# A change to a kernel

A Trainium2 kernel in raw Bass. Each change is traced through the code before it is run; then its result is given, and at the end why.

## The inputs

From the reference program:

~~~python
kernel_name = 'mk_macaron_d2_jaxref_r8_16f5ef'
~~~

The reference program's inputs, by name, type and shape:

~~~text
L0_attn_x: float32 [2, 2048, 128]
L0_attn_ln_w: float32 [128]
L0_attn_ln_b: float32 [128]
L0_attn_in_proj_w: float32 [772, 128]
L0_attn_conv_w: float32 [512, 4]
L0_attn_conv_b: float32 [512]
L0_attn_dt_bias: float32 [4]
L0_attn_A_log: float32 [4]
L0_attn_D: float32 [4]
L0_attn_norm_w: float32 [256]
L0_attn_out_proj_w: float32 [128, 256]
L0_ffn_weight: float32 [128, 128]
L0_ffn_gate_w: float32 [8, 128]
L0_ffn_lora_U: float32 [8, 16, 128]
L0_ffn_lora_V: float32 [8, 128, 16]
L1_attn_Wq: float32 [128, 128]
L1_attn_bq: float32 [128]
L1_attn_Wk: float32 [128, 128]
L1_attn_bk: float32 [128]
L1_attn_Wv: float32 [128, 128]
L1_attn_bv: float32 [128]
L1_attn_Wp: float32 [128, 128]
L1_attn_bp: float32 [128]
L1_ffn_gate_w: float32 [8, 128]
L1_ffn_experts_gate_up: float32 [8, 352, 128]
L1_ffn_experts_down: float32 [8, 128, 176]
L1_ffn_shared_gate_w: float32 [352, 128]
L1_ffn_shared_up_w: float32 [352, 128]
L1_ffn_shared_down_w: float32 [128, 352]
L1_ffn_shared_expert_gate_w: float32 [1, 128]
~~~

## The kernel

This version passes the check below. Parts that the changes do not touch are left out, as marked.

~~~python
from contextlib import ExitStack
from itertools import accumulate
import numpy as np
import concourse.bass as bass
import concourse.mybir as mybir
from concourse.alu_op_type import AluOpType as ALU
ACT = mybir.ActivationFunctionType
F32 = mybir.dt.float32
BF16 = mybir.dt.bfloat16
U32 = mybir.dt.uint32
I32 = mybir.dt.int32
AX = mybir.AxisListType
P = 128
BATCH, SEQ, DM = 2, 2048, 128
TILES_PER_BLOCK = 4
T4 = range(TILES_PER_BLOCK)
BT = TILES_PER_BLOCK * P
NBLK = BATCH * SEQ // BT
BLK_PER_BATCH = SEQ // BT
E0, RANK = 8, 16
UG = E0 * RANK + E0
HEADS, HDIM, DSTATE, DCONV = 4, 64, 128, 4
DINNER = HEADS * HDIM
XBC_CHUNKS = (DINNER + 2 * DSTATE) // P
# ... lines 25 to 30 stand in the diff
SCH = 3
SCW = -(-ISHARED // (2 * SCH)) * 2
GATES = E1 + 1
GB = 2
NGROUP = NBLK // GB
NT = GB * TILES_PER_BLOCK
# ... lines 37 to 46 left out
PROJ_W = (XBC_CHUNKS * P, DINNER + HEADS, XBC_CHUNKS * DCONV, XBC_CHUNKS, 1, 1)
SCAN_W = (HEADS, HEADS, HEADS, DINNER // P, DINNER // P * DM, P, P)
GATES_W = (E1, GATES, E1 * E1, NT, MAXT, SCH * SCW, SCH * SCW, SCH * DM)
ATTN_W = (AHEADS, QKV, QKV, DM, DM)
EPS = 1e-5
ATANH = [2.0 / (2 * k + 1) for k in range(8)]
STEP = 26.1
# ... lines 54 to 59 stand in the diff
SORTED_AT = 10.8
PAIR_AT = 25.3
PACE = 3.12
COMBINED_AT = 14.9
KV_AT = 73.0
SECOND_AT = [189.0, 216.0, 233.0, 282.0, 336.0, 338.0, 462.0, 452.0]
# ... lines 66 to 71 stand in the diff
SECOND = [FIRST[7] + t for t in SECOND_AT]
GATED = [t + GATED_AT for t in FINISH] + [t + GATED_AGAIN_AT for t in SECOND]
SORTED = [GATED[GB * g + GB - 1] + SORTED_AT for g in range(ROUNDS * NGROUP)]
PAIR = [[SORTED[g] + PAIR_AT + PACE * k for k in range(PAIRS)] for g in range(ROUNDS * NGROUP)]
COMBINED = [PAIR[i // GB][-1] + COMBINED_AT + 10.0 * (i % GB) for i in range(ROUNDS * NBLK)]
# ... lines 77 to 86 stand in the diff
sx0 sx1 sx2 sx3 e_tr e_xT e_gu e_silu e_h e_trh e_hT e_down e_y sy0 sy1 sy2 sy3 gather0 gather1 c_add store
k_var k_rstd k_shift k_xn k_turn k_xT k_qkv k_bias k_sub k_exp k_k k_q k_ctx k_ctxsum k_cm
# ... lines 89 to 101 left out
    def up(self, name, by=1, late=None):
        self.step[name] = by
        self.times[name].append(self.now + (late or (self.late if by == 1 else TRANSFER)))
        return self.sems[name], by
# ... lines 106 to 130 left out
    def wait_ge(self, name, value):
        if value > self.seen.get(name, 0):
            self.seen[name] = value
            assert self.signals.when(name, value) is not None or name == "const", (name, value)
            self.engine.wait_ge(self.signals.sems[name], value)
class Bank:
    def __init__(self, tile):
        self.tile, self.freed = tile, ("const", 0)
class Two:
    def __init__(self, tile, banks):
        self.tile, self.banks = tile, banks
    def frees(self, name, value):
        for bank in self.banks:
            bank.freed = (name, value)
class Banks:
    def __init__(self, psum, signals):
        self.psum, self.signals, self.held = psum, signals, {}
        self.banks = [Bank(psum[:, n, :]) for n in range(8)]
    def free(self, n, begin=0.0):
        freed = [self.signals.when(*k.freed) for k in self.banks]
        spans = [(freed[k:k + n], k) for k in range(9 - n)]
        return sorted((max(*span, begin), -k if n == 1 else k) for span, k in spans if None not in span)
    def take(self, key):
        self.held[key] = self.banks[-self.free(1, self.signals.since)[0][1]]
        return self.held[key]
# ... lines 156 to 159 left out
    def tile(self, *key):
        return self.held[key].tile
# ... lines 162 to 164 left out
        before = {}
# ... lines 166 to 195 left out
        self.piece, self.before, self.done = piece, before, -1
# ... lines 197 to 205 left out
        self.banks = [(1 if name == "bank" else 2, n) for name, n in needs if name in ("bank", "two")]
# ... lines 207 to 225 left out
def build(nc, d, out):
    with ExitStack() as ctx:
        def sb(name, shape, dt=F32):
            return ctx.enter_context(nc.sbuf_tensor(name, shape, dt))
        def ring(name, shape, n=2, dt=F32):
            return [sb(f"{name}{i}", shape, dt) for i in range(n)]
        def turned(tiles):
            return [t[:, :, :].rearrange("p j c -> p (j c)") for t in tiles]
        S = Signals({name: ctx.enter_context(nc.semaphore(name)) for name in SEMAPHORES})
        xs = sb("xs", [P, NBLK * TILES_PER_BLOCK, DM])
        ones = sb("ones", [P, P])
# ... lines 237 to 243 left out
        w_ffn0 = sb("w_ffn0", [P, sum(FFN0_W)])
        ident, w0, ug0, v0 = views(w_ffn0, *FFN0_W)
        w_proj = sb("w_proj", [P, sum(PROJ_W)])
        xbc_w, zdt_w, conv_w, conv_b, ln_w, ln_b = views(w_proj, *PROJ_W)
        conv_w = rows_of(conv_w, XBC_CHUNKS)
        w_scan = sb("w_scan", [P, sum(SCAN_W)])
        dt_bias, a_log, d_skip, norm_w, out_w, tri_incl, tri_strict = views(w_scan, *SCAN_W)
        out_w = rows_of(out_w, DINNER // P)
        w_gates = sb("w_gates", [P, sum(GATES_W)])
        first_key, gate1, below, tile_start, slot_tile, sg_w, su_w, sd_w = views(w_gates, *GATES_W)
        below, sd_w = rows_of(below, E1), rows_of(sd_w, SCH)
        w_attn = sb("w_attn", [P, sum(ATTN_W)])
        head_mask, qkv_w, qkv_b, p_w, p_b = views(w_attn, *ATTN_W)
        a_exp = sb("a_exp", [P, HEADS])
        gu_w = sb("gu_w", [P, E1 * 2 * IEXP])
        d_w = sb("d_w", [IHALF, E1 * 2 * DM])
        banks = Banks(ctx.enter_context(nc.psum_tensor("psum", [P, 8, 512], F32)), S)
        LNW = 4 * 6 + 4 * 2 + 4 + 4 + 4
        f0_ln = ring("f0_ln", [P, LNW])
        f0_xn = ring("f0_xn", [P, 4, DM])
        f0_xT = turned(f0_xn)
        f0_ex = ring("f0_ex", [P, 2, 2, E0])
        f0_gg = ring("f0_gg", [P, 2, 2, E0])
        f0_mx = ring("f0_mx", [P, 3, 2, 2])
# ... lines 268 to 275 stand in the diff
        m_g = ring("m_g", [P, 4, DINNER])
        m_dt = ring("m_dt", [P, 11, 4 * HEADS])
        m_ex = ring("m_ex", [P, 3, 4 * HEADS])
        m_rs = ring("m_rs", [P, 3, 4])
        m_seg = ring("m_seg", [P, HEADS, P])
        m_et = m_seg
        m_ch = ring("m_ch", [P, 10 * P], CHUNKS)
# ... lines 283 to 311 left out
        k_xT = turned(k_xn)
        k_qkv = ring("k_qkv", [P, 4, VW])
        k_st = sb("k_st", [P, 3, 4 * 2 * AHEADS])
# ... lines 315 to 320 stand in the diff
        o_oT = turned(o_o)
        sorted_x = [nc.dram_tensor(f"sorted_x{i}", [MAXT * P, DM], F32, kind="Internal").ap() for i in range(2)]
        sorted_y = [nc.dram_tensor(f"sorted_y{i}", [MAXT * P, DM], F32, kind="Internal").ap() for i in range(2)]
        x_tiles = d["x"].rearrange("(t p) c -> p t c", p=P)
# ... lines 325 to 332 left out
        def per_head(ap):
            return ap.unsqueeze(2).broadcast_to([P, HEADS, HDIM])
# ... lines 335 to 337 left out
        def m_ln_parts(t):
            two = lambda a: t[:, a:a + 8].rearrange("p (k j) -> p k j", k=2)
# ... lines 340 to 345 stand in the diff
                on.wait_ge("const", 3)
                for _ in range(int(S.filled - FILLED * late / FILLER)):
                    e.matmul(bank.tile[:, 0:P], ones[:, :], ones[:, :], start=True, stop=True)
                S.filled = 0
# ... lines 350 to 353 left out
            def ffn0(i):
                T, _, b = FFN0[i]
                s = i % 2
                yield T + 4.0, 0.43, ("bank", 1), ("w_ffn0", 16), ("f0_xn", i + 1)
                bank = banks.take(("f0_x", i))
                on.wait_ge(*bank.freed)
                keep_busy(bank)
                on.wait_ge("w_ffn0", 16)
                on.wait_ge("f0_xn", i + 1)
                transposes(bank, lambda j: f0_xn[s][:, j, :]).then_inc(*S.up("f0_turn"))
                bank.freed = ("f0_xT", i + 1)
                yield T + 5.5, 0.93, ("two", 1), ("f0_xT", i + 1)
                two = banks.take_two(("f0_ug", i))
                on.wait_ge(*two.banks[0].freed)
                on.wait_ge(*two.banks[1].freed)
                keep_busy(two.banks[1])
                on.wait_ge("f0_xT", i + 1)
                for j in T4:
                    last = e.matmul(two.banks[j // 2].tile[:, (j % 2) * UG:(j % 2 + 1) * UG], f0_xT[s][:, j * P:(j + 1) * P],
                                    ug0[:, :], start=True, stop=True)
                last.then_inc(*S.up("f0_ug"))
                two.frees("f0_tg", i + 1)
                yield T + 10.0, 0.44, ("bank", 1), ("f0_tg", i + 1)
                bank = banks.take(("f0_tg", i))
                on.wait_ge(*bank.freed)
                keep_busy(bank)
                on.wait_ge("f0_tg", i + 1)
                transposes(bank, lambda j: f0_tg[s][:, j, :]).then_inc(*S.up("f0_tgT"))
                bank.freed = ("f0_tT", i + 1)
                yield T + 11.5, 1.78, ("bank", 1), ("f0_tT", i + 1)
                bank = banks.take(("f0_out", i))
                on.wait_ge(*bank.freed)
                keep_busy(bank)
                on.wait_ge("f0_tT", i + 1)
                for j in T4:
                    o = bank.tile[:, j * P:(j + 1) * P]
                    e.matmul(o, f0_xT[s][:, j * P:(j + 1) * P], w0[:, :], start=True, stop=False)
                    last = e.matmul(o, f0_tT[s][:, j * P:(j + 1) * P], v0[:, :], start=False, stop=True)
                last.then_inc(*S.up("f0_out"))
                bank.freed = ("f0_res", i + 1)
                yield None
            def mamba(b):
                T, s, first = MAMBA[b], b % 2, b % BLK_PER_BATCH == 0
                xT, cv, dtt = m_xT[s], m_cv[s], m_dt[s]
                dt3 = dtt[:, :, :].rearrange("p k (j h) -> p k j h", h=HEADS)
                yield T + 8.0, 0.44, ("bank", 1), ("m_xn", b + 1)
                bank = banks.take(("m_x", b))
                on.wait_ge(*bank.freed)
                keep_busy(bank)
                on.wait_ge("m_xn", b + 1)
                transposes(bank, lambda j: m_xb[s][:, j, :]).then_inc(*S.up("m_turn"))
                bank.freed = ("m_xT", b + 1)
                for j in T4:
                    yield T + 9.5 + j * 0.6, 0.43, ("bank", 1), ("m_z", 4 * b + j), ("w_proj", 16), ("m_xT", b + 1), ("m_out", b - 1), ("m_gated", 4 * b - 4)
                    bank = banks.take(("m_z", 4 * b + j))
                    on.wait_ge(*bank.freed)
                    keep_busy(bank)
                    on.wait_ge("w_proj", 16)
                    on.wait_ge("m_xT", b + 1)
# ... lines 413 to 425 stand in the diff
                keep_busy(bank)
                on.wait_ge("w_scan", 16)
                on.wait_ge("const", 3)
                on.wait_ge("m_dta", b + 1)
                n = 4 * HEADS
                e.matmul(bank.tile[:, 0:n], tri_incl[:, :], dtt[:, 9, :], start=True, stop=True)
                e.matmul(bank.tile[:, n:2 * n], tri_strict[:, :], dtt[:, 9, :], start=True, stop=True)
                e.matmul(bank.tile[:, 2 * n:3 * n], ones[:, :], dtt[:, 9, :],
                         start=True, stop=True).then_inc(*S.up("m_sums"))
                bank.freed = ("m_exps", b + 1)
                yield None
            def chunk(b, j):
                s, first = b % 2, b % BLK_PER_BATCH == 0
                cv = m_cv[s]
# ... lines 440 to 455 stand in the diff
                bank = banks.take(("m_D", k))
                on.wait_ge(*bank.freed)
                on.wait_ge("m_seg", k + 1)
                e.matmul(bank.tile[:, :], tri_strict[:, :], m_seg[k % 2][:, :, :].rearrange("p h t -> p (h t)"),
                         start=True, stop=True).then_inc(*S.up("m_D"))
                bank.freed = ("m_decay", k + 1)
                yield t + 4.0, 0.43, ("bank", 1), ("m_xds", k + 1)
# ... lines 463 to 465 left out
                on.wait_ge("m_xds", k + 1)
                e.matmul(bank.tile[:, 0:DINNER], ch[:, 2 * P:3 * P], ch[:, 6 * P:8 * P],
                         start=True, stop=True).then_inc(*S.up("m_S"))
# ... lines 469 to 478 left out
                on.wait_ge("m_M", k + 1)
                on.wait_ge("m_xdt", k + 1)
# ... lines 481 to 484 left out
                last.then_inc(*S.up("m_Y"))
                bank.freed = ("m_y", k + 1)
                yield None
            def finish(b):
                T, s = FINISH[b], b % 2
                for c in range(DINNER // P):
# ... lines 491 to 494 left out
                    on.wait_ge("m_gated", 4 * b + 4)
# ... lines 496 to 506 left out
                last.then_inc(*S.up("m_out"))
                bank.freed = ("m_res", b + 1)
                yield None
            def gates(i):
# ... lines 511 to 523 left out
                on.wait_ge("w_gates", 16)
# ... lines 525 to 555 left out
            def sort(g):
# ... lines 557 to 561 left out
                on.wait_ge("const", 8)
# ... lines 563 to 568 left out
            def experts(g, t):
# ... lines 570 to 579 left out
                on.wait_ge("w_experts", 16 * 2)
# ... lines 581 to 611 left out
            def attn_kv(b):
# ... lines 613 to 620 left out
                for j in T4:
# ... lines 622 to 625 left out
                    on.wait_ge("w_attn", 16)
# ... lines 627 to 634 left out
                on.wait_ge("const", 8)
# ... lines 636 to 642 left out
            def attn_out(b):
# ... lines 644 to 650 left out
                transposes(bank, lambda j: a_q[b % BLK_PER_BATCH][:, j, :]).then_inc(*S.up("o_turn"))
# ... lines 652 to 658 left out
                on.wait_ge("k_cm", b // BLK_PER_BATCH + 1)
# ... lines 660 to 687 left out
        def vector_program(e, on):
# ... lines 689 to 709 left out
                _, mv, _, rstd, shifted = ln_parts(t)
                e.scalar_tensor_tensor(shifted, mv[:, :, 0], -1.0, rstd, ALU.mult, ALU.mult).then_inc(*S.up(done))
# ... lines 712 to 722 stand in the diff
                on.wait_ge("f0_rstd", i + 1)
                shift(f0_ln[s], "f0_shift")
                yield T + 6.6, 0.4, ("f0_ug", i + 1)
                ex, mx, sm, rs, gg = f0_ex[s], f0_mx[s][:, 0, :, :], f0_mx[s][:, 1, :, :], f0_mx[s][:, 2, :, :], f0_gg[s]
                ug = banks.tile("f0_ug", i)[:, :, 0:2 * UG].rearrange("p k (j c) -> p k j c", c=UG)
                logits = ug[:, :, :, E0 * RANK:]
                wide = lambda ap: ap.unsqueeze(3).broadcast_to([P, 2, 2, E0])
                on.wait_ge("f0_ug", i + 1)
                own(e.tensor_reduce(mx, logits, AX.X, ALU.max))
                settled()
                e.tensor_tensor(ex[:, :, :, :], logits, wide(mx), ALU.subtract).then_inc(*S.up("f0_sub"))
                yield T + 7.5, 1.4, ("f0_exp", i + 1), ("f0_out", i - 1)
                on.wait_ge("f0_exp", i + 1)
                own(e.tensor_reduce(sm, ex[:, :, :, :], AX.X, ALU.add))
                settled()
                own(e.reciprocal(rs, sm))
                settled()
                own(e.scalar_tensor_tensor(gg[:, :, :, :], ex[:, :, :, :], 1.0 / RANK, wide(rs), ALU.mult, ALU.mult))
                settled()
                on.wait_ge("f0_out", i - 1)
                for k in range(2):
                    last = e.tensor_tensor(f0_tg[s][:, 2 * k:2 * k + 2, :].rearrange("p j (e r) -> p j e r", r=RANK),
                                           ug[:, k, :, 0:E0 * RANK].rearrange("p j (e r) -> p j e r", r=RANK),
                                           gg[:, k, :, :].unsqueeze(3).broadcast_to([P, 2, E0, RANK]), ALU.mult)
                last.then_inc(*S.up("f0_tg"))
                yield T + 13.0, 0.68, ("f0_out", i + 1)
                on.wait_ge("f0_out", i + 1)
                e.scalar_tensor_tensor(x, banks.tile("f0_out", i)[:, :].rearrange("p (j c) -> p j c", c=DM), 0.5, x,
                                       ALU.mult, ALU.add).then_inc(*S.up("f0_res"))
                yield None
            def mamba(b):
                T, s, first, x = MAMBA[b], b % 2, b % BLK_PER_BATCH == 0, blk(b)
                dtt, cv, g, ex = m_dt[s], m_cv[s], m_g[s], m_ex[s]
# ... lines 756 to 767 left out
                e.tensor_scalar(grown, rstd[:, 0, :], 1.0, None, ALU.add).then_inc(*S.up("m_shift"))
                for j in T4:
                    yield T + 11.0 + 0.6 * j, 0.16, ("m_dtraw", 4 * b + j), ("m_silu_z", 4 * b + j + 1), ("m_gated", 4 * b - 4), ("w_scan", 16)
                    on.wait_ge("w_scan", 16)
                    on.wait_ge("m_gated", 4 * b - 4)
# ... lines 773 to 797 left out
                own(e.scalar_tensor_tensor(row(8), row(0), 0.0, row(7), ALU.max, ALU.add))
                settled()
# ... lines 800 to 809 stand in the diff
                        v = e.scalar_tensor_tensor(cv[:, c, :], pre[:, tap:tap + BT], conv_w[:, c, tap:tap + 1], cv[:, c, :],
                                                   ALU.mult, ALU.add)
                        if tap < HALO - 1:
                            own(v)
                            settled()
                    v.then_inc(*S.up("m_conv"))
# ... lines 816 to 819 left out
            def chunk(b, j):
# ... lines 821 to 827 left out
                on.wait_ge("m_G", k + 1)
                e.tensor_tensor(gm, banks.tile("m_G", k)[:, 0:P], tri_incl[:, :], ALU.mult).then_inc(*S.up("m_gm"))
                yield t + 2.5, 0.82, ("m_decay", k + 1), ("m_gm", k + 1)
                on.wait_ge("m_decay", k + 1)
                on.wait_ge("m_gm", k + 1)
                e.tensor_tensor(et[:, :, :], et[:, :, :], gm.unsqueeze(1).broadcast_to([P, HEADS, P]),
                                ALU.mult).then_inc(*S.up("m_M"))
                yield t + 5.0, 0.42, ("m_S", k + 1), ("m_Y", k - 1), ("m_stateq", carried(k + 1))
                on.wait_ge("m_S", k + 1)
                on.wait_ge("m_Y", k - 1)
                if first and j == 0:
                    on.wait_ge("m_stateq", carried(k))
                    e.tensor_copy(new[:, :], banks.tile("m_S", k)[:, 0:DINNER]).then_inc(*S.up("m_state"))
                else:
                    on.wait_ge("m_stateq", carried(k + 1))
                    e.tensor_tensor(new[:, :], state_q[:, :], banks.tile("m_S", k)[:, 0:DINNER],
                                    ALU.add).then_inc(*S.up("m_state"))
                yield t + 6.0, 1.27, ("m_Y", k + 1), ("m_dx", k + 1)
                ybank = banks.tile("m_Y", k)
                on.wait_ge("m_Y", k + 1)
                on.wait_ge("m_dx", k + 1)
# ... lines 849 to 857 left out
            def finish(b):
                T, s, x = FINISH[b], b % 2, blk(b)
                yield T + 5.0, 1.15, ("m_out", b + 1), ("m_rrms", b + 1), ("m_sum", b + 1)
                on.wait_ge("m_out", b + 1)
# ... lines 862 to 864 left out
                    last = e.scalar_tensor_tensor(x[:, j, :], banks.tile("m_out", b)[:, j * P:(j + 1) * P],
                                                  m_rs[s][:, 2, j:j + 1], x[:, j, :], ALU.mult, ALU.add)
                last.then_inc(*S.up("m_res"))
                yield None
            def gates(i):
# ... lines 870 to 887 left out
                most, first, again = (g_s[s][:, k, :] for k in range(3))
# ... lines 889 to 892 left out
                on.wait_ge("w_gates", 16)
# ... lines 894 to 948 left out
            def sort(g):
# ... lines 950 to 955 left out
                on.wait_ge("const", 8)
# ... lines 957 to 1039 left out
            def attn_kv(b):
# ... lines 1041 to 1050 left out
                on.wait_ge("w_attn", 16)
# ... lines 1052 to 1076 left out
                on.wait_ge("o_addq", b - BLK_PER_BATCH + 1)
                on.wait_ge("o_turn", b - BLK_PER_BATCH + 1)
# ... lines 1079 to 1116 left out
            on.wait_ge("const", 1)
# ... lines 1118 to 1123 left out
        def scalar_program(e, on):
            def normalise(dst, src, t, done):
                _, _, _, rstd, shifted = ln_parts(t)
                for j in T4:
                    last = e.activation(dst[:, j, :], src[:, j, :], ACT.Identity, scale=rstd[:, j:j + 1],
                                        bias=shifted[:, j:j + 1])
                last.then_inc(*S.up(done))
            def copy(dst, src, done):
                e.activation(dst, src, ACT.Copy).then_inc(*S.up(done))
            def ffn0(i):
                T, _, b = FFN0[i]
                s = i % 2
                yield T + 3.0, 1.65, ("f0_shift", i + 1), ("f0_out", i - 1)
                on.wait_ge("f0_shift", i + 1)
                on.wait_ge("f0_out", i - 1)
                normalise(f0_xn[s], blk(b), f0_ln[s], "f0_xn")
                yield T + 4.7, 0.6, ("f0_turn", i + 1)
                on.wait_ge("f0_turn", i + 1)
                copy(f0_xT[s][:, :], banks.tile("f0_x", i)[:, :], "f0_xT")
                yield T + 7.2, 0.23, "exp", ("f0_sub", i + 1)
                on.wait_ge("f0_sub", i + 1)
                ex = f0_ex[s][:, :, :, :]
                e.activation(ex, ex, ACT.Exp).then_inc(*S.up("f0_exp"))
                yield T + 10.7, 0.6, ("f0_tgT", i + 1)
                on.wait_ge("f0_tgT", i + 1)
                copy(f0_tT[s][:, :], banks.tile("f0_tg", i)[:, :], "f0_tT")
                yield None
            def mamba(b):
# ... lines 1152 to 1167 stand in the diff
                    yield T + 10.2 + 0.6 * j, 0.38, "silu", ("m_silu_z", 4 * b + j), ("m_z", 4 * b + j + 1), ("m_out", b - 1)
# ... lines 1169 to 1177 stand in the diff
                    on.wait_ge("m_conv", k - 3)
                    on.wait_ge("m_halo_out", k - 3)
                    e.activation(pre[:, HALO:HALO + BT], bank[:, :], ACT.Copy)
                    on.wait_ge("m_Y", 4 * b - 4)
                    e.activation(cv[:, c, :], bank[:, :], ACT.Identity, scale=conv_w[:, c, HALO:HALO + 1],
                                 bias=conv_b[:, c:c + 1]).then_inc(*S.up("m_tap"))
                yield T + 23.2, 0.21, "exp", ("m_sums", b + 1), ("m_y", 4 * b - 4), ("m_stateq", carried(4 * b - 4))
                on.wait_ge("m_sums", b + 1)
                on.wait_ge("m_y", 4 * b - 4)
                on.wait_ge("m_stateq", carried(4 * b - 4))
                e.activation(ex[:, :, :], banks.tile("m_sums", b)[:, 0:12 * HEADS].rearrange("p (k n) -> p k n", k=3),
                             ACT.Exp).then_inc(*S.up("m_exps"))
                yield None
            def residual(b):
# ... lines 1192 to 1195 left out
                for j in T4:
                    last = e.activation(x[:, j, :], x[:, j, :], ACT.Identity, scale=grown[:, j:j + 1],
                                        bias=shifted[:, 0, j:j + 1])
                last.then_inc(*S.up("m_sum"))
                yield None
            def softplus(b):
                dtt = m_dt[b % 2]
                yield MAMBA[b] + 13.6, 0.21, "exp", ("m_neg", b + 1)
# ... lines 1204 to 1212 stand in the diff
            def chunk(b, j):
                s, g = b % 2, m_g[b % 2]
                t, k = CHUNK[b][j], 4 * b + j
                yield t + 1.0, 1.1, "exp", ("m_tr", k + 1), ("m_gated", k + 1 - CHUNKS), ("m_D", k + 1)
                on.wait_ge("m_tr", k + 1)
                on.wait_ge("m_gated", k + 1 - CHUNKS)
                copy(m_ch[k % CHUNKS][:, 0:3 * P], banks.tile("m_tr", k)[:, 0:3 * P], "m_xt")
                on.wait_ge("m_D", k + 1)
                e.activation(m_et[k % 2][:, :, :], banks.tile("m_D", k)[:, :].rearrange("p (h t) -> p h t", h=HEADS),
                             ACT.Exp).then_inc(*S.up("m_decay"))
                yield t + 10.0, 0.4, ("m_gated", k + 1), ("m_rrms", b - 1), ("m_res", b - 1), ("m_sq", k)
                on.wait_ge("m_gated", k + 1)
                on.wait_ge("m_rrms", b - 1)
                on.wait_ge("m_res", b - 1)
# ... lines 1227 to 1229 left out
            def finish(b):
                T, s = FINISH[b], b % 2
                for c in range(DINNER // P):
# ... lines 1233 to 1236 left out
                    e.activation(m_gT[s][:, c, :], banks.tile("m_gT", k)[:, :], ACT.Copy,
                                 scale=norm_w[:, c:c + 1]).then_inc(*S.up("m_gT"))
                yield None
            def gates(i):
# ... lines 1241 to 1257 left out
                e.activation(g_s[s][:, 6, :], logits[:, :, E1], ACT.Exp, scale=-1.0).then_inc(*S.up("g_sgexp"))
                e.activation(g_g[s][:, 0, :], g_g[s][:, 0, :], ACT.Exp).then_inc(*S.up("g_exp"))
                for c in range(SCH):
# ... lines 1261 to 1264 left out
                    e.activation(s_sg[s][0:SCW, c, :], banks.tile("s_gate", k)[0:SCW, :], ACT.Silu).then_inc(*S.up("s_silu"))
                yield None
            def experts(g, t):
# ... lines 1268 to 1276 left out
                e.activation(h, banks.tile("e_gu", k)[:, 0:m, 0:IEXP], ACT.Silu).then_inc(*S.up("e_silu"))
# ... lines 1278 to 1305 left out
            def decays():
                yield MAMBA[0] + 3.5, 0.1, "exp", ("w_scan", 16)
                on.wait_ge("w_scan", 16)
                e.activation(a_exp[:, :], a_log[:, :], ACT.Exp).then_inc(*S.up("a_exp"))
                yield None
            e.dma_start(w_ffn0[:, :], d["w_ffn0"]).then_inc(*S.up("w_ffn0", 16))
# ... lines 1312 to 1318 stand in the diff
                  + [attn_kv(b) for b in range(NBLK)] + [attn_out(b) for b in range(NBLK)])
        def gpsimd_program(e, on):
            def inverse_root(t, done):
                _, _, veps, rstd, _ = ln_parts(t)
                on.wait_ge("const", 1)
                e.tensor_tensor(rstd, veps, neghalf[:, :], ALU.pow).then_inc(*S.up(done))
            def ffn0(i):
                yield FFN0[i][0] + 2.0, 1.02, ("f0_var", i + 1)
                on.wait_ge("f0_var", i + 1)
                inverse_root(f0_ln[i % 2], "f0_rstd")
                yield None
            def mamba(b):
                T, s, first, x = MAMBA[b], b % 2, b % BLK_PER_BATCH == 0, blk(b)
                dtt, ex, g, rs = m_dt[s], m_ex[s], m_g[s], m_rs[s]
                _, veps, rstd, _, _ = m_ln_parts(m_ln[s])
                yield T + 2.0, 1.64, ("m_var", b + 1)
# ... lines 1335 to 1356 stand in the diff
                dtt, ex, g = m_dt[b % 2], m_ex[b % 2], m_g[b % 2]
                t, k = CHUNK[b][j], 4 * b + j
                hj = slice(j * HEADS, (j + 1) * HEADS)
                ch = m_ch[k % CHUNKS]
# ... lines 1361 to 1364 left out
                on.wait_ge("m_Y", k - 1)
                e.tensor_tensor(m_seg[k % 2][:, :, :], tri_incl[:, :].unsqueeze(1).broadcast_to([P, HEADS, P]),
                                dtt[:, 9, hj].unsqueeze(2).broadcast_to([P, HEADS, P]), ALU.mult).then_inc(*S.up("m_seg"))
                yield t + 1.5, 1.73, ("m_xt", k + 1), ("m_gated", k + 1 - CHUNKS), ("m_dtr", b + 1)
                on.wait_ge("m_xt", k + 1)
                on.wait_ge("m_gated", k + 1 - CHUNKS)
                e.tensor_tensor(heads(x_dt), xh, per_head(dtt[:, 8, hj]), ALU.mult).then_inc(*S.up("m_xdt"))
                on.wait_ge("m_dtr", b + 1)
                e.tensor_tensor(heads(x_dtr), xh, per_head(dtt[:, 10, hj]), ALU.mult).then_inc(*S.up("m_xds"))
                e.tensor_tensor(heads(x_d), xh, per_head(d_skip[:, :]), ALU.mult).then_inc(*S.up("m_dx"))
# ... lines 1375 to 1383 left out
                e.tensor_tensor(g[:, j, :], ch[:, 8 * P:10 * P], g[:, j, :], ALU.mult).then_inc(*S.up("m_gated"))
                yield None
            def finish(b):
# ... lines 1387 to 1389 left out
                on.wait_ge("m_res", b - 1)
# ... lines 1391 to 1455 left out
            def attn_out(b):
# ... lines 1457 to 1459 left out
                on.wait_ge("w_attn", 16)
                e.tensor_tensor(x, x, p_b[:, :].unsqueeze(1).broadcast_to([P, 4, DM]), ALU.add).then_inc(*S.up("o_bias"))
                yield T + 6.0, 1.23, ("o_div", b + 1)
                on.wait_ge("o_div", b + 1)
                e.tensor_tensor(o_o[0][:, :, :], o_o[0][:, :, :], a_q[b % BLK_PER_BATCH][:, :, :], ALU.add).then_inc(*S.up("o_addq"))
                yield None
            e.memset(neghalf[:, :], -0.5).then_inc(*S.up("const"))
            e.memset(zero, 0.0).then_inc(*S.up("const"))
            e.memset(ones[:, :], 1.0).then_inc(*S.up("const"))
            e.memset(ones_b[:, :], 1.0)
            for n in range(2):
                e.memset(r_any[n][:, NT * E1:], 0.0).then_inc(*S.up("const"))
                e.memset(k_qkv[n][:, :, QKV:VW], 1.0)
            e.memset(r_before[:, 0, 0:E1], 0.0).then_inc(*S.up("const"))
            e.memset(r_before[:, 1, 0:E1], 0.0).then_inc(*S.up("const"))
            def tri_cast():
                yield MAMBA[0] + 1.0, 0.55, ("w_scan", 16)
# ... lines 1477 to 1484 stand in the diff
                  + [attn_kv(b) for b in range(NBLK)] + [attn_out(b) for b in range(NBLK)])
        def sync_program(e, on):
            def issued(kilobytes):
                S.now += max(0.5, kilobytes / LOADED)
# ... lines 1489 to 1495 stand in the diff
            load_block(0)
# ... lines 1497 to 1502 stand in the diff
            for name, tile, kilobytes in (("gu_w", gu_w, 1408), ("d_w", d_w, 704)):
                issued(kilobytes)
                e.dma_start(tile[:, :], d[name]).then_inc(*S.up("w_experts", 16))
            load("w_attn", w_attn[:, :], 520)
            on.wait_ge("const", 2)
# ... lines 1508 to 1527 left out
            def store(b):
                t = b * TILES_PER_BLOCK
                yield COMBINED[NBLK + b] + 15.0, 0.0, ("c_add", NBLK + b + 1)
                on.wait_ge("c_add", NBLK + b + 1)
                e.dma_start(out_tiles[:, t:t + TILES_PER_BLOCK, :], blk(b)).then_inc(*S.up("store", 16))
# ... lines 1533 to 1539 left out
        Waits(nc.sync, S).wait_ge("store", 16 * NBLK)
def every_row(a):
    return np.broadcast_to(np.asarray(a, np.float32).reshape(1, -1), (P, np.size(a)))
def side_by_side(*arrays):
    return np.concatenate([np.asarray(a, np.float32).reshape(P, -1) for a in arrays], axis=1)
def kernel(**inputs):
# ... lines 1546 to 1549 left out
    conv = DINNER + 2 * DSTATE
# ... lines 1551 to 1555 left out
    u, x1 = np.arange(P), np.arange(E1)
    arrays = {
        "x": i["L0_attn_x"].reshape(-1, DM),
        "w_ffn0": side_by_side(
            np.eye(P), i["L0_ffn_weight"].T,
            np.concatenate([i["L0_ffn_lora_U"].reshape(-1, DM), i["L0_ffn_gate_w"]]).T,
            i["L0_ffn_lora_V"].transpose(0, 2, 1).reshape(-1, DM)),
        "w_proj": side_by_side(
# ... lines 1564 to 1569 stand in the diff
            u[:, None] <= u[None, :], u[:, None] > u[None, :]),
        "w_gates": side_by_side(
            every_row(E1 - x1), np.concatenate([i["L1_ffn_gate_w"], i["L1_ffn_shared_expert_gate_w"]]).T,
            every_row(x1[None, :] < x1[:, None]), every_row(P * np.arange(NT)), every_row(np.arange(MAXT)),
# ... lines 1574 to 1591 left out
~~~

## The check

Each version is built for the chip and then run in the instruction-level simulator with its race detector on. The run must end, and the outputs must be finite and agree with the reference within bounds. A version can fail by a data race, a semaphore race, a deadlock, NaN or inf, wrong values, a read of memory that it has not written, or a refusal by the build. The simulator fills memory that was never written with NaN and refuses most reads of bytes that still belong to an earlier tile. The race detector takes semaphore waits and drains, with what follows from them, as order. Queue order serves between TensorE's matmuls and transposes, except in the row-tile case below; on another engine it does not order a compute instruction's write after an earlier compute instruction's read, whatever the distance. It also counts as data races, when nothing orders them, two engines on one PSUM bank and 32-partition quadrant, reads included; two matmuls from different row tiles of one tiling mode into one bank and quadrant; and two Pool instructions in which different Q7 cores both read or both write the same 16 partitions, the cores being counted from each operand's start partition. A wait on an engine's compute instruction covers its earlier compute instructions. Most reads of SBUF or PSUM bytes last written under another tensor's name are refused, padding included.

## Change 1, to the kernel above

~~~diff
--- before.py
+++ after.py
@@ -25,6 +25,9 @@
 CH_B, CH_C = DINNER // P, DINNER // P + 1
 HALO = DCONV - 1
 CHUNKS = 3
+FOLDED = [(2, 3), ()]
+TAPPED = [tuple(c for c in range(XBC_CHUNKS) if c not in folded) for folded in FOLDED]
+SCALED = tuple(sorted(set(FOLDED[0]) | set(FOLDED[1])))
 E1, IEXP, ISHARED = 8, 176, 352
 TOPK = 2
 IHALF = IEXP // 2
@@ -54,6 +57,8 @@
 MAMBA_AT = 16.9
 CHUNK_AT = 29.6
 GAP = 6.0
+TAP_STEP = 2.2
+FOLD_AT = 13.0
 FINISH_AT = 11.7
 AGAIN = 3.36
 GATED_AT = 17.1
@@ -66,6 +71,8 @@
 GATED_AGAIN_AT = 40.9
 FIRST = [STEP * b for b in range(NBLK)]
 MAMBA = [t + MAMBA_AT for t in FIRST]
+TAPPED_BY = [sum(len(TAPPED[k // BLK_PER_BATCH]) for k in range(b)) for b in range(NBLK + 1)]
+FOLDED_BY = [XBC_CHUNKS * b - n for b, n in enumerate(TAPPED_BY)]
 CHUNK = [[t + CHUNK_AT + GAP * j for j in T4] for t in MAMBA]
 FINISH = [t[3] + FINISH_AT for t in CHUNK]
 FFN0 = sorted([(FIRST[b], 0, b) for b in range(NBLK)] + [(FINISH[b] + AGAIN, 1, b) for b in range(NBLK)])
@@ -77,10 +84,10 @@
 KV = [COMBINED[b] + KV_AT for b in range(4)] + [max(COMBINED[b] + KV_AT, SECOND[b - 4] + 16.0) for b in range(4, NBLK)]
 FFN0_AT = {(again, b): i for i, (_, again, b) in enumerate(FFN0)}
 SEMAPHORES = """
-x0 x1 x2 x3 x4 x5 x6 x7 w_ffn0 w_proj w_scan w_gates w_experts w_attn const a_exp
+x0 x1 x2 x3 x4 w_ffn0 w_proj w_scan w_gates w_experts w_attn const a_exp
 f0_var f0_rstd f0_shift f0_xn f0_turn f0_xT f0_ug f0_sub f0_exp f0_tg f0_tgT f0_tT f0_out f0_res
 m_var m_rstd m_shift m_xn m_sum m_turn m_xT m_z m_silu_z m_dtraw m_neg m_spexp m_dta m_sums m_exps m_dtr
-m_xbc m_tap m_halo_in m_halo_out m_conv m_cv m_seg m_tr m_G m_xt m_gm m_D m_decay m_xdt m_xds m_dx m_M m_S m_Y
+w_taps w_fold m_fold m_cvf m_xbc m_tap m_halo_in m_halo_out m_conv m_cv m_seg m_tr m_G m_xt m_gm m_D m_decay m_xdt m_xds m_dx m_M m_S m_Y
 m_state m_stateq m_y m_gated m_sq m_rrms m_gturn m_gT m_out m_res
 g_var g_rstd g_shift g_xn g_turn g_xT g_logits g_sub g_sgexp g_exp g_any g_weight s_gate s_up s_silu s_h s_down s_res
 r_before r_rank r_free r_slot r_expert zero0 zero1 scatter0 scatter1
@@ -268,8 +275,9 @@
         f0_tg = ring("f0_tg", [P, 4, DM])
         f0_tT = turned(f0_tg)
         m_ln = ring("m_ln", [P, LNW + 4 + 4 + 4 + 4])
-        m_xb = ring("m_xb", [P, 4, DM])
-        m_xT = turned(m_xb)
+        m_xh = ring("m_xh", [P, HALO + BT])
+        m_xb = [t[:, HALO:].rearrange("p (j c) -> p j c", j=4) for t in m_xh]
+        m_xT = [t[:, HALO:] for t in m_xh]
         m_halo = ring("m_halo", [P, XBC_CHUNKS, HALO])
         m_pre = ring("m_pre", [P, HALO + BT], XBC_CHUNKS)
         m_cv = ring("m_cv", [P, XBC_CHUNKS, BT])
@@ -315,6 +323,7 @@
         a_q = ring("a_q", [P, 4, DM], BLK_PER_BATCH)
         a_ctx = ring("a_ctx", [P, DM + 1])
         a_cm = ring("a_cm", [P, DM + AHEADS])
+        fold_w = {c: a_q[n] for n, c in enumerate(SCALED)}
         o_qT = sb("o_qT", [P, BT])
         o_di = ring("o_di", [P, 2, 2, AHEADS])
         o_o = ring("o_o", [P, 4, DM], 1)
@@ -340,6 +349,14 @@
             return t[:, 24:32].rearrange("p (j s) -> p j s", s=2), two(32), two(40), two(48), t[:, 56:60]
         def expert_loads(e):
             return 16 * (e // 4 + 1)
+        def x_loads(b):
+            return 16 if b < 4 else 16 * (NBLK - 4)
+        def kept(b):
+            return list(enumerate(TAPPED[b // BLK_PER_BATCH], TAPPED_BY[b]))
+        def left(b, n):
+            return 0 if b % BLK_PER_BATCH == 0 else TAPPED_BY[b - 1] + n + 1
+        def folded(b):
+            return list(enumerate(FOLDED[b // BLK_PER_BATCH], FOLDED_BY[b]))
         def tensor_program(e, on):
             def keep_busy(bank):
                 late = max(0.0, S.when(*bank.freed) - S.since)
@@ -413,13 +430,24 @@
                     e.matmul(bank.tile[:, 0:DINNER + HEADS], xT[:, j * P:(j + 1) * P], zdt_w[:, :],
                              start=True, stop=True).then_inc(*S.up("m_z"))
                     bank.freed = ("m_dtraw", 4 * b + j + 1)
-                for c in range(XBC_CHUNKS):
-                    yield T + 12.0 + 2.2 * c, 0.86, ("bank", 1), ("m_xbc", 4 * b + c), ("m_Y", 4 * b - 4), ("m_conv", 4 * b + c - 3)
-                    bank = banks.take(("m_xbc", 4 * b + c))
+                for n, (k, c) in enumerate(kept(b)):
+                    yield T + 12.0 + TAP_STEP * n, 0.86, ("bank", 1), ("m_xbc", k), ("m_Y", 4 * b - 4), ("m_conv", k - 3)
+                    bank = banks.take(("m_xbc", k))
                     on.wait_ge(*bank.freed)
                     e.matmul(bank.tile[:, :], xbc_w[:, c * P:(c + 1) * P], xT[:, :],
                              start=True, stop=True).then_inc(*S.up("m_xbc"))
-                    bank.freed = ("m_tap", 4 * b + c + 1)
+                    bank.freed = ("m_tap", k + 1)
+                for n, (k, c) in enumerate(folded(b)):
+                    yield T + FOLD_AT + 3.6 * n, 3.43, ("bank", 1), ("w_fold", len(SCALED)), ("m_fold", k), ("m_cvf", k - 1)
+                    bank = banks.take(("m_fold", k))
+                    on.wait_ge(*bank.freed)
+                    keep_busy(bank)
+                    on.wait_ge("w_fold", len(SCALED))
+                    for tap in range(DCONV):
+                        last = e.matmul(bank.tile[:, :], fold_w[c][:, tap, :], m_xh[s][:, tap:tap + BT],
+                                        start=(tap == 0), stop=(tap == DCONV - 1))
+                    last.then_inc(*S.up("m_fold"))
+                    bank.freed = ("m_cvf", k + 1)
                 yield T + 20.0, 0.66, ("bank", 1), ("m_y", 4 * b - 4), ("w_scan", 16), ("const", 3), ("m_dta", b + 1)
                 bank = banks.take(("m_sums", b))
                 on.wait_ge(*bank.freed)
@@ -440,16 +468,19 @@
                 t, k = CHUNK[b][j], 4 * b + j
                 tok = slice(j * P, (j + 1) * P)
                 ch = m_ch[k % CHUNKS]
-                yield t, 1.4, ("bank", 3), ("m_gated", k + 1 - CHUNKS), ("m_cv", 4 * b + 3), ("m_cv", 4 * b + 4), ("m_seg", k + 1)
+                yield (t, 1.4, ("bank", 3), ("m_gated", k + 1 - CHUNKS), ("m_cv", TAPPED_BY[b + 1]), ("m_cvf", FOLDED_BY[b + 1]),
+                       ("m_seg", k + 1))
                 bank = banks.take(("m_tr", k))
                 on.wait_ge(*bank.freed)
                 keep_busy(bank)
-                on.wait_ge("m_cv", 4 * b + 3)
+                on.wait_ge("m_cv", TAPPED_BY[b + 1] - (CH_C in TAPPED[b // BLK_PER_BATCH]))
+                on.wait_ge("m_cvf", FOLDED_BY[b + 1] - (CH_C in FOLDED[b // BLK_PER_BATCH]))
                 transposes(bank, lambda c: cv[:, c, tok], 3).then_inc(*S.up("m_tr"))
                 bank.freed = ("m_xt", k + 1)
                 bank = banks.take(("m_G", k))
                 on.wait_ge(*bank.freed)
-                on.wait_ge("m_cv", 4 * b + 4)
+                on.wait_ge("m_cv", TAPPED_BY[b + 1])
+                on.wait_ge("m_cvf", FOLDED_BY[b + 1])
                 e.matmul(bank.tile[:, 0:P], cv[:, CH_B, tok], cv[:, CH_C, tok],
                          start=True, stop=True).then_inc(*S.up("m_G"))
                 bank.freed = ("m_gm", k + 1)
@@ -712,11 +743,11 @@
             def ffn0(i):
                 T, again, b = FFN0[i]
                 x, s = blk(b), i % 2
-                yield T, 1.48, ("m_res", b + 1) if again else (f"x{b}", 16), ("f0_xn", i - 1)
+                yield T, 1.48, ("m_res", b + 1) if again else (f"x{min(b, 4)}", x_loads(b)), ("f0_xn", i - 1)
                 if again:
                     on.wait_ge("m_res", b + 1)
                 else:
-                    on.wait_ge(f"x{b}", 16)
+                    on.wait_ge(f"x{min(b, 4)}", x_loads(b))
                 on.wait_ge("f0_xn", i - 1)
                 variances(x, f0_ln[s], "f0_var")
                 yield T + 2.8, 0.2, ("f0_rstd", i + 1)
@@ -800,10 +831,9 @@
                 on.wait_ge("a_exp", 1)
                 e.scalar_tensor_tensor(dt3[:, 9, :, :], dt3[:, 8, :, :], -1.0, a_exp[:, :].unsqueeze(1).broadcast_to([P, 4, HEADS]),
                                        ALU.mult, ALU.mult).then_inc(*S.up("m_dta"))
-                for c in range(XBC_CHUNKS):
-                    k = 4 * b + c
-                    yield T + 15.0 + 2.2 * c, 2.5, ("m_conv", k), ("m_tap", k + 1), ("m_halo_in", k + 1)
-                    pre = m_pre[c]
+                for n, (k, c) in enumerate(kept(b)):
+                    yield T + 15.0 + TAP_STEP * n, 2.5, ("m_conv", k), ("m_tap", k + 1), ("m_halo_in", k + 1)
+                    pre = m_pre[k % 4]
                     on.wait_ge("m_tap", k + 1)
                     on.wait_ge("m_halo_in", k + 1)
                     for tap in range(HALO):
@@ -1152,16 +1182,24 @@
                 T, s, x = MAMBA[b], b % 2, blk(b)
                 dtt, cv, g, ex = m_dt[s], m_cv[s], m_g[s], m_ex[s]
                 _, _, rstd, shifted, _ = m_ln_parts(m_ln[s])
-                yield T + 3.0, 1.65, ("m_shift", b + 1), ("m_xbc", 4 * b - 4)
+                yield T + 3.0, 1.65, ("m_shift", b + 1), ("m_xbc", TAPPED_BY[max(b - 1, 0)]), ("m_fold", FOLDED_BY[max(b - 1, 0)])
                 on.wait_ge("m_shift", b + 1)
-                on.wait_ge("m_xbc", 4 * b - 4)
+                on.wait_ge("m_xbc", TAPPED_BY[max(b - 1, 0)])
+                on.wait_ge("m_fold", FOLDED_BY[max(b - 1, 0)])
                 for j in T4:
                     last = e.activation(m_xb[s][:, j, :], x[:, j, :], ACT.Identity, scale=rstd[:, 1, j:j + 1],
                                         bias=shifted[:, 1, j:j + 1])
                 last.then_inc(*S.up("m_xn"))
-                yield T + 8.7, 0.78, ("w_proj", 16), ("m_turn", b + 1), ("m_out", b - 1)
+                yield (T + 8.7, 1.0, ("w_proj", 16), ("m_turn", b + 1), ("m_out", b - 1), ("const", 3), ("m_fold", FOLDED_BY[b]))
                 on.wait_ge("w_proj", 16)
                 on.wait_ge("m_turn", b + 1)
+                on.wait_ge("m_fold", FOLDED_BY[b])
+                if FOLDED[b // BLK_PER_BATCH] and b % BLK_PER_BATCH == 0:
+                    on.wait_ge("const", 3)
+                    e.activation(m_xh[s][:, 0:HALO], ones[:, 0:HALO], ACT.Copy, scale=0.0)
+                if FOLDED[b // BLK_PER_BATCH] and b % BLK_PER_BATCH < BLK_PER_BATCH - 1:
+                    e.activation(m_xh[1 - s][:, 0:HALO], banks.tile("m_x", b)[:, BT - HALO:], ACT.Identity, scale=ln_w[:, 0:1],
+                                 bias=ln_b[:, 0:1])
                 e.activation(m_xT[s][:, :], banks.tile("m_x", b)[:, :], ACT.Identity, scale=ln_w[:, 0:1],
                              bias=ln_b[:, 0:1]).then_inc(*S.up("m_xT"))
                 for j in T4:
@@ -1169,9 +1207,9 @@
                     on.wait_ge("m_out", b - 1)
                     on.wait_ge("m_z", 4 * b + j + 1)
                     e.activation(g[:, j, :], banks.tile("m_z", 4 * b + j)[:, 0:DINNER], ACT.Silu).then_inc(*S.up("m_silu_z"))
-                for c in range(XBC_CHUNKS):
-                    k, pre = 4 * b + c, m_pre[c]
-                    yield (T + 12.5 + 2.2 * c, 1.3, ("m_tap", k), ("m_xbc", k + 1), ("m_conv", k - 3), ("m_halo_out", k - 3),
+                for n, (k, c) in enumerate(kept(b)):
+                    pre = m_pre[k % 4]
+                    yield (T + 12.5 + TAP_STEP * n, 1.3, ("m_tap", k), ("m_xbc", k + 1), ("m_conv", k - 3), ("m_halo_out", k - 3),
                            ("m_Y", 4 * b - 4))
                     bank = banks.tile("m_xbc", k)
                     on.wait_ge("m_xbc", k + 1)
@@ -1204,9 +1242,16 @@
                 on.wait_ge("m_neg", b + 1)
                 e.activation(dtt[:, 2, :], dtt[:, 1, :], ACT.Exp).then_inc(*S.up("m_spexp"))
                 yield None
-            def conv(b, c):
-                cv, k = m_cv[b % 2], 4 * b + c
-                yield MAMBA[b] + (17.5 + 2.2 * c if c < 3 else 23.0), 0.63, "silu", ("m_conv", k + 1)
+            def folds(b, k, c):
+                cv = m_cv[b % 2]
+                yield MAMBA[b] + 17.0, 0.7, "silu", ("m_fold", k + 1), ("m_Y", 4 * b - 4)
+                on.wait_ge("m_fold", k + 1)
+                on.wait_ge("m_Y", 4 * b - 4)
+                e.activation(cv[:, c, :], banks.tile("m_fold", k)[:, :], ACT.Silu, bias=conv_b[:, c:c + 1]).then_inc(*S.up("m_cvf"))
+                yield None
+            def conv(b, n, k, c):
+                cv = m_cv[b % 2]
+                yield MAMBA[b] + (17.5 + TAP_STEP * n if n < 3 else 23.0), 0.63, "silu", ("m_conv", k + 1)
                 on.wait_ge("m_conv", k + 1)
                 e.activation(cv[:, c, :], cv[:, c, :], ACT.Silu).then_inc(*S.up("m_cv"))
                 yield None
@@ -1312,7 +1357,8 @@
             e.dma_start(w_proj[:, :], d["w_proj"]).then_inc(*S.up("w_proj", 16))
             return ([decays()] + [ffn0(i) for i in range(len(FFN0))] + [mamba(b) for b in range(NBLK)]
                   + [residual(b) for b in range(NBLK)] + [softplus(b) for b in range(NBLK)]
-                  + [conv(b, c) for b in range(NBLK) for c in range(XBC_CHUNKS)]
+                  + [conv(b, n, k, c) for b in range(NBLK) for n, (k, c) in enumerate(kept(b))]
+                  + [folds(b, k, c) for b in range(NBLK) for k, c in folded(b)]
                   + [chunk(b, j) for b in range(NBLK) for j in T4] + [finish(b) for b in range(NBLK)]
                   + [gates(i) for i in range(ROUNDS * NBLK)]
                   + [experts(g, t) for g in range(ROUNDS * NGROUP) for t in range(PAIRS)]
@@ -1335,22 +1381,22 @@
                 on.wait_ge("m_var", b + 1)
                 on.wait_ge("const", 1)
                 e.tensor_tensor(rstd, veps, neghalf[:, :].unsqueeze(1).broadcast_to([P, 2, 4]), ALU.pow).then_inc(*S.up("m_rstd"))
-                for c in range(XBC_CHUNKS):
-                    k, pre = 4 * b + c, m_pre[c]
-                    yield T + 11.5 + 2.2 * c, 0.19, ("m_halo_in", k), ("m_conv", k - 3), ("m_halo_out", k - 3)
+                for n, (k, c) in enumerate(kept(b)):
+                    pre = m_pre[k % 4]
+                    yield T + 11.5 + TAP_STEP * n, 0.19, ("m_halo_in", k), ("m_conv", k - 3), ("m_halo_out", k - 3), ("m_halo_out", left(b, n))
                     on.wait_ge("m_conv", k - 3)
                     on.wait_ge("m_halo_out", k - 3)
+                    on.wait_ge("m_halo_out", left(b, n))
                     if first:
                         e.memset(pre[:, 0:HALO], 0.0).then_inc(*S.up("m_halo_in"))
                     else:
                         e.tensor_copy(pre[:, 0:HALO], m_halo[(b + 1) % 2][:, c, :]).then_inc(*S.up("m_halo_in"))
                 yield None
-            def halo(b, c):
-                k = 4 * b + c
-                yield MAMBA[b] + 14.5 + 2.2 * c, 0.19, ("m_tap", k + 1), ("m_halo_in", k + 1)
+            def halo(b, n, k, c):
+                yield MAMBA[b] + 14.5 + TAP_STEP * n, 0.19, ("m_tap", k + 1), ("m_halo_in", k + 1)
                 on.wait_ge("m_tap", k + 1)
                 on.wait_ge("m_halo_in", k + 1)
-                e.tensor_copy(m_halo[b % 2][:, c, :], m_pre[c][:, BT:BT + HALO]).then_inc(*S.up("m_halo_out"))
+                e.tensor_copy(m_halo[b % 2][:, c, :], m_pre[k % 4][:, BT:BT + HALO]).then_inc(*S.up("m_halo_out"))
                 yield None
             def chunk(b, j):
                 first = b % BLK_PER_BATCH == 0
@@ -1477,8 +1523,17 @@
                 on.wait_ge("w_scan", 16)
                 e.tensor_copy(tri_b[:, :], tri_incl[:, :]).then_inc(*S.up("const"))
                 yield None
-            return ([tri_cast()] + [ffn0(i) for i in range(len(FFN0))] + [mamba(b) for b in range(NBLK)]
-                  + [halo(b, c) for b in range(NBLK) for c in range(XBC_CHUNKS)]
+            def taps():
+                for c in SCALED:
+                    yield MAMBA[0] + 2.0, 1.15, ("w_proj", 16), ("w_taps", 16 * len(SCALED))
+                    on.wait_ge("w_proj", 16)
+                    on.wait_ge("w_taps", 16 * len(SCALED))
+                    e.tensor_tensor(fold_w[c][:, :, :], fold_w[c][:, :, :],
+                                    xbc_w[:, c * P:(c + 1) * P].unsqueeze(1).broadcast_to([P, DCONV, P]),
+                                    ALU.mult).then_inc(*S.up("w_fold"))
+                yield None
+            return ([tri_cast(), taps()] + [ffn0(i) for i in range(len(FFN0))] + [mamba(b) for b in range(NBLK)]
+                  + [halo(b, n, k, c) for b in range(NBLK) for n, (k, c) in enumerate(kept(b))]
                   + [chunk(b, j) for b in range(NBLK) for j in T4] + [finish(b) for b in range(NBLK)]
                   + [gates(i) for i in range(ROUNDS * NBLK)] + [scatter(g) for g in range(ROUNDS * NGROUP)]
                   + [combine(i) for i in range(ROUNDS * NBLK)]
@@ -1489,7 +1544,7 @@
             def load_block(b):
                 t = b * TILES_PER_BLOCK
                 issued(256)
-                e.dma_start(xs[:, t:t + TILES_PER_BLOCK, :], x_tiles[:, t:t + TILES_PER_BLOCK, :]).then_inc(*S.up(f"x{b}", 16))
+                e.dma_start(xs[:, t:t + TILES_PER_BLOCK, :], x_tiles[:, t:t + TILES_PER_BLOCK, :]).then_inc(*S.up(f"x{min(b, 4)}", 16))
             def load(name, tile, kilobytes):
                 issued(kilobytes)
                 e.dma_start(tile, d[name]).then_inc(*S.up(name, 16))
@@ -1497,6 +1552,9 @@
             load_block(1)
             load("w_scan", w_scan[:, :], 270)
             load_block(2)
+            for n, c in enumerate(SCALED):
+                issued(256)
+                e.dma_start(fold_w[c][:, :, :], d["taps"][:, n, :, :]).then_inc(*S.up("w_taps", 16))
             load("w_gates", w_gates[:, :], 610)
             for b in range(3, NBLK):
                 load_block(b)
@@ -1564,6 +1622,8 @@
             in_proj[DINNER:DINNER + conv].T, np.concatenate([in_proj[:DINNER], in_proj[DINNER + conv:]]).T,
             i["L0_attn_conv_w"].reshape(XBC_CHUNKS, P, DCONV).transpose(1, 0, 2),
             i["L0_attn_conv_b"].reshape(XBC_CHUNKS, P).T, i["L0_attn_ln_w"], i["L0_attn_ln_b"]),
+        "taps": every_row(i["L0_attn_conv_w"].reshape(XBC_CHUNKS, P, DCONV)[list(SCALED)].transpose(0, 2, 1)).reshape(
+            P, len(SCALED), DCONV, P),
         "w_scan": side_by_side(
             every_row(i["L0_attn_dt_bias"]), every_row(i["L0_attn_A_log"]), every_row(i["L0_attn_D"]),
             i["L0_attn_norm_w"].reshape(-1, P).T, i["L0_attn_out_proj_w"].T.reshape(-1, P, DM).transpose(1, 0, 2),
~~~

### Trace

1. The diff in order.
 - Constants: `FOLDED`, `TAPPED`, `SCALED`, `TAP_STEP`, `FOLD_AT`, `TAPPED_BY`, `FOLDED_BY`.
 - Semaphores: x5, x6, x7 go; `w_taps`, `w_fold`, `m_fold`, `m_cvf` come.
 - Buffers: `m_xh` [P,515] replaces `m_xb`, with views from column 3; `fold_w` aliases `a_q[0]`, `a_q[1]`.
 - Helpers: `x_loads`, `kept`, `left`, `folded`.
 - TensorE: xbc matmuls counted by `kept`, new fold groups, new chunk waits.
 - VectorE: x waits, taps on `m_pre[k % 4]`.
 - ScalarE: new WAR waits, two halo writes, `folds`, renumbered `conv`.
 - Pool: `halo_in` and `halo` renumbered, `taps()` scales the weights.
 - Sync and host: x4 shared, two tap DMAs, the `taps` array.

2. Counts. XBC_CHUNKS is 4 and CH_C is 3. `TAPPED` = [(0,1),(0,1,2,3)], `SCALED` = (2,3). `TAPPED_BY` = 0,2,4,6,8,12,16,20,24 and `FOLDED_BY` = 0,2,4,6,8,8,8,8,8. `kept(0)` gives (0,0),(1,1); `kept(3)` gives (6,0),(7,1); `kept(4)` gives (8,0)..(11,3); `kept(7)` ends at (23,3). `folded(3)` gives (6,2),(7,3).

3. Can a wait on shared x4 be met by mixed increments? Blocks 4 to 7 add 16 each, 64 in all, and `x_loads(b)` asks for 16*(8-4)=64. Only the full total satisfies it, so partial DMA completions cannot mislead. The same holds for `w_taps`: two DMAs, wait 32. Blocks 0 to 3 keep their own 16.

4. Who writes `fold_w`? Two DMAs fill [128,4,128] from `d["taps"][:, n, :, :]`; Pool waits w_proj 16 and w_taps 32, multiplies by `xbc_w[:, c*P:(c+1)*P]` broadcast over taps, and raises `w_fold` to 2. TensorE waits `w_fold` 2. All operands are in SBUF, so Pool can reach them. The host array has, for each row, conv_w[c*128+q, tap] at [n, tap, q], and the product is therefore w[tap,q]*W[k,q], right as a stationary operand with K on partitions.

5. Fold values. `m_xh[s][:, tap:tap+BT]` at column t+tap holds x at t+tap-3; tap 3 is the current token, matching `conv_w[:, c, HALO:HALO+1]` in the tapped form. The last column is 514, inside 515. `start` is only at tap 0 and `stop` at tap 3, on a bank taken for this group alone, 512 fp32, one full bank. Bias comes in the Silu, the same sum as before. A zero halo gives zero history, as the old memset did.

6. Halo columns 0:3: written before read? Block 0: `ones` times 0.0 to `m_xh[0]`, after const 3; also the last three columns of bank m_x to `m_xh[1]`. Both precede the m_xT increment on ScalarE. Block 1's fold follows its own z matmuls in the same generator, which waited m_xT 2, and that covers block 0's ScalarE writes. Block 2 reads `m_xh[0]`, written during block 1; block 3 reads `m_xh[1]`, written during block 2. Block 3 writes none and block 4 needs none.

7. Can ScalarE overwrite the halo while TensorE still reads it? In block b it writes slot 1-s, read by folds of b-1. `on.wait_ge("m_fold", FOLDED_BY[b])` covers every fold below b: b=2 waits 4, which is blocks 0 and 1. TensorE z and xbc reads of that slot start at column 3, so the bytes are disjoint.

8. Overwriting the main columns: writing `m_xb[s]` in block b needs b-2 finished. The waits are m_xbc `TAPPED_BY[b-1]` and m_fold `FOLDED_BY[b-1]`. b=2: 2 and 2, all of block 0. b=5: 8 and 8, block 3. b=7: 16, block 5. Block 0 and 1 wait 0. Z matmuls are earlier TensorE instructions than those.

9. `m_pre[k % 4]`. Slot k was last used by k-4. VectorE reads end at m_conv k-3, Pool's halo read at m_halo_out k-3; ScalarE and Pool wait both. For k=8 in block 4, slot 0, the previous user is k=4 in block 2: waits 5 and 5, correct.

10. `m_halo` across blocks. Block 1, n=0 reads `m_halo[0][:,0,:]`, made by halo(0,0), raising m_halo_out to 1; `left(1,0)`=0+0+1=1. `left(3,1)`=4+2=6, and halo(2,1) has k=5, count 6. `left(5,3)`=8+4=12, and halo(4,3) has k=11. Without this wait k-3 would have been short in batch 0; the new line closes it. The overwrite in halo(b) waits m_halo_in k+1, after the reads of b-1.

11. Chunk waits. Block 0: the transposes of chunks 0..2 need m_cv 2 and m_cvf 1; G needs m_cvf 2. Is m_cvf 1 surely chunk 2? Both `folds` pieces are planned at +17.0, but chunk 3 needs m_fold 2 and stands later in the list; chunk 2 is ready no later. The picking lines are left out; nothing printed reverses them. Block 4: m_cv 12-1=11 and m_cvf 8, then 12. Both match the old 4b+3 and 4b+4 meaning.

12. `folds` writes `cv[:, c, :]` after m_Y 4b-4, so TensorE's reads from b-2 are done, and after m_fold k+1. The bank is freed by m_cvf k+1, after ScalarE's read, so no second engine meets it. Block 4 tap writes to `m_cv[0][:,2]` wait m_Y 12.

13. Can attention overwrite `a_q[0]` or `a_q[1]` while folds read them? The a_q writer is in left-out lines. Folds of block 3 sit near 78.3+16.9+13+3.6=112. GATED[1] is 102.3+17.1=119.4, and the first KV comes at least 10.8+25.3+14.9+73 later, beyond 243. By then VectorE has waited block 3's m_Y (planned by about 150), which TensorE produced after m_fold 8. An attention write issued behind such a wait is ordered. The name is still a_q, so no foreign-tensor read arises.

14. Deadlock. Every new runtime wait has a counterpart among the yield conditions or an already seen value, and `assert self.signals.when(...)` demands an emitted producer. Each wait therefore points back in emission order. m_fold `FOLDED_BY[b]` at MAMBA[b]+8.7 refers to folds planned about 18 earlier.

15. Legality and space. Operand starts at 12 bytes are fp32 aligned, as the Trainium skill's SBUF page requires element alignment only. Growth is 24 bytes over two tiles plus padding. Semaphores grow by one; the printed names plus two hidden lines stay below the 256 on the core, of which some are reserved, though the builder's own reserve is not shown.

16. Weighing. No certain fault emerges. The riskiest new access is the reuse of `a_q` as fold weights, held by block 3's m_Y and m_cvf chain; next is the halo write into the other slot, closed by `on.wait_ge("m_fold", FOLDED_BY[b])`. The forecast is that the version runs and agrees with the reference.

Verdict before the run: it passes the check (chance of passing: 87 in 100).

### Result

The version passed the check.

## Why change 1 passed

A near version read memory that it had not written, or went out of bounds:

~~~text
RuntimeError: Attempt to read data for sbuf tensor m_halo0 (id: 35) accessed memory that's uninitialized
~~~

From that version to this one:

~~~diff
--- before.py
+++ after.py
@@ -354,4 +354,6 @@
         def kept(b):
             return list(enumerate(TAPPED[b // BLK_PER_BATCH], TAPPED_BY[b]))
+        def left(b, n):
+            return 0 if b % BLK_PER_BATCH == 0 else TAPPED_BY[b - 1] + n + 1
         def folded(b):
             return list(enumerate(FOLDED[b // BLK_PER_BATCH], FOLDED_BY[b]))
@@ -1382,7 +1384,8 @@
                 for n, (k, c) in enumerate(kept(b)):
                     pre = m_pre[k % 4]
-                    yield T + 11.5 + TAP_STEP * n, 0.19, ("m_halo_in", k), ("m_conv", k - 3), ("m_halo_out", k - 3)
+                    yield T + 11.5 + TAP_STEP * n, 0.19, ("m_halo_in", k), ("m_conv", k - 3), ("m_halo_out", k - 3), ("m_halo_out", left(b, n))
                     on.wait_ge("m_conv", k - 3)
                     on.wait_ge("m_halo_out", k - 3)
+                    on.wait_ge("m_halo_out", left(b, n))
                     if first:
                         e.memset(pre[:, 0:HALO], 0.0).then_inc(*S.up("m_halo_in"))
~~~

The easiest place to break is the three-column conv history. Block b reads `m_halo[(b + 1) % 2][:, c, :]`, which the previous block's `halo` writes. With four tapped chunks in every block, `on.wait_ge("m_halo_out", k - 3)` gave exactly that count: 4(b-1)+c+1.

In batch 0 the change keeps only two chunks per block, so `TAPPED_BY` is 0, 2, 4, 6. Block 1 has k = 2 and 3, so k-3 is -1 and 0, no wait at all, while the writers raise `m_halo_out` to 1 and 2. Blocks 2 and 3 fall short by two as well. `left(b, n)` restores 1, 2 in block 1, 3, 4 in block 2 and 5, 6 in block 3. In blocks 5 to 7 it equals k-3.

The near version lacks only `left` and its two uses, one in the `yield` conditions and one as a wait. Its message names `m_halo0` as uninitialized. Of the blocks reading that tile, block 3 would find block 0's stale bytes and blocks 5 and 7 still have the full count, so the read is very likely block 1's `tensor_copy`. Both run on Pool, in its order, and the bytes were still unwritten, so the missing condition let that copy be issued before `halo(0, ...)`, and did not only leave it unordered. The rule, that a tile's producer must be issued before the read and be ordered before it by a wait or an explicit drain, comes from the code, the message and the check's text.

On a chip. No chip run of this version is shown, and a pass in the simulator leaves that open.

The trace in hindsight. Step 10 decided it: it computed `left(1,0)` = 1, `left(3,1)` = 6 and `left(5,3)` = 12, and said k-3 "would have been short in batch 0", which the near run bears out. Step 11, on which fold raises `m_cvf` to 1, and step 13, on the attention writer of `a_q`, rested on left-out lines and planned times. The pass settles both for the simulated program, as it does step 15's doubt about the builder's semaphore reserve.

To carry over. When a change makes the number of pieces per block vary, recompute every wait written as a fixed offset such as k-3: it may have guarded both slot reuse and the handover from the previous block, and only one of these follows the new numbering.
